# Graph network stack: spline, attention, three convolutions and SAGE neighbour sums

A Trainium2 kernel in raw Bass, and a series of changes to it. Each change is traced through the code, then its result is given.

The kernel runs a spline layer, an attention layer, three convolution layers and a SAGE layer over a graph, with one block of instructions per engine and semaphores between them. In the neighbour sums, sparse edge groups go through one-hot matmuls, while a dense part of the graph is kept in DRAM as uint8 counts and streamed in `NQ` = 13 passes of `NU` = 14 units. For each unit, `load_panels` fills `panel[u % NP]` (seven slots), `turn_dense` on the scalar engine converts it into `counts[u % 2]`, and `dense_unit` on the tensor engine accumulates it into `psC`. `panel_loaded` counts loads by 16, `panel_turned` counts conversions above a start of `LEAD`, and `panel_used` counts consumed units above a start of 1. At the end of a pass `psC` is moved to `quad_sum`, folded into `psE`, and added to the node rows by the vector engine.

## The inputs

The reference program's inputs, by name, type and shape:

~~~text
x: float32 [12500, 64]
src: int32 [200000]
dst: int32 [200000]
edge_attr_3: float32 [200000, 3]
L0_gnn_W: float32 [8, 64, 64]
L0_gnn_root: float32 [64, 64]
L0_gnn_gamma: float32 [64]
L0_gnn_beta: float32 [64]
L1_gnn_W_l: float32 [64, 64]
L1_gnn_W_r: float32 [64, 64]
L1_gnn_att: float32 [64]
L1_gnn_bias: float32 [64]
L2_gnn_W0: float32 [64, 64]
L2_gnn_b0: float32 [64]
L2_gnn_W1: float32 [64, 64]
L2_gnn_b1: float32 [64]
L2_gnn_W2: float32 [64, 64]
L2_gnn_b2: float32 [64]
L3_gnn_W: float32 [64, 128]
L3_gnn_b: float32 [64]
~~~

## The kernel

This version passes the check below. Parts that the changes do not touch are left out, as marked.

~~~python
import concourse.bass as bass
from concourse import mybir
from contextlib import ExitStack
def gnn_stack_kernel(
    nc, x, src, dst, edge_attr, W0, root, gamma, beta, W_l, W_r, att, bias1,
    gW0, gb0, gW1, gb1, gW2, gb2, W3, b3, out,
):
    fp32 = mybir.dt.float32
    bf16 = mybir.dt.bfloat16
    fp32r = mybir.dt.float32r
    i32 = mybir.dt.int32
    u8 = mybir.dt.uint8
    ALU = mybir.AluOpType
    ACT = mybir.ActivationFunctionType
    AX = mybir.AxisListType.X
    P = 128
    N, F = x.shape
    E = src.shape[0]
    D = edge_attr.shape[1]
    KS = W0.shape[0]
    T = (N + P - 1) // P
    TF = N // P
    NR = N - TF * P
    J = 4
    S = 8
    SD = 4
    GE = J * P
    NG = -(-E // (GE * S)) * S
    IT = NG // S
    NB = -(-NG * J // P)
    CH = NB * P
    EB = E // (P * P)
    ER = (E - EB * P * P) // P
    EL = E - EB * P * P - ER * P
    BG = 28
    BC = BG * J
    NBLK = NG // BG
    TG = 7
    NT = T // TG
    TS = 2 * TG
    NS = T // TS
    assert NBLK * BG == NG and NBLK % 2 == 0 and 2 * BG % S == 0 and BG > 2 * S
    assert TS * NS == T and NT % 2 == 0 and KS == 2 ** D and D == 3 and 2 * F == P
    ID = 35
    DC = ID * S * J
    DB = ID * S // (2 * BG)
    SB = 41
    S0 = 1
    NX = 1
    NY = 13
    TWIN = 2
    MANY = 2048
    QT = 4
    QC = QT * P
    NQ = 13
    QROWS = P * T
    UB = 7
    NU = T // UB
    UC = UB * QC
    NP = 7
    CAP = 120
    LEAD = 4
    SI = ID + 1
    QI = 1
    LI = SI + NQ * QI
    NSC = 2 * (NBLK // 2 - S0) + NX + NBLK
    DP = NSC * SB + NY
    FAR = 1 << 24
    JR, JS = 16, 64
    assert DB * 2 * BG == ID * S and DC == DP and LI == IT and NU * UB == T and NU % 2 == 0 and BG <= SB <= 2 * BG
    assert MANY <= TWIN * DC and MANY <= 2048 and MANY + P * DC <= E and (NQ * QROWS + JR) * QC < 2 ** 27 and JR * QC == P * JS and NQ * QROWS % JR == 0 and 2 * UC == 4 * 2 * TG * P and NU == 2 * NP and S * GE >= MANY and P % F == 0
    BIG = 1.0e30
    EPS = 1e-5
    SLOPE = 0.2
    spline_tab = nc.dram_tensor("spline_tab", (T * P, F), fp32).ap()
    gat_tab = nc.dram_tensor("gat_tab", (T * P, 2 * F), fp32).ap()
    sum_tab = nc.dram_tensor("sum_tab", (T * P, 2 * F), fp32).ap()
    dst_rows = nc.dram_tensor("dst_rows", (CH * P,), fp32).ap()
    dense = nc.dram_tensor("dense", ((NQ * QROWS + JR) * QC, 1), u8).ap()
    dense_rows = dense[0:NQ * QROWS * QC, :].rearrange("(q p x) o -> p q (x o)", q=NQ, p=P)
    bounds_dram = nc.dram_tensor("bounds_dram", (NB * P // J * 2,), i32).ap()
    ctx = ExitStack()
    with ctx:
        def sb(name, shape, dt=fp32):
            return ctx.enter_context(nc.sbuf_tensor(name, shape, dt))
        def pb(name, cols):
            return ctx.enter_context(nc.psum_tensor(name, [P, cols], fp32))
        def sem(name):
            return ctx.enter_context(nc.semaphore(name))
        X = sb("X", [P, T * F])
        A = sb("A", [P, T * F])
        RC = T * F + F
        AC = T * F + T * 3 * F // 2 + RC
        with nc.sbuf_tensor("arena", [P, AC], fp32) as arena:
            H = arena[:, 0:T * F]
            Q = arena[:, T * F:AC - RC].bitcast(bf16)
            R = arena[:, AC - RC:AC]
# ... lines 98 to 100 left out
        o = 2 * T * F
        counts = [arena_r[:, o + w * UC:o + (w + 1) * UC] for w in range(2)]
        o += 2 * UC
        quad_sum = arena[:, o:o + QC]
        o += QC
        arena_panels = arena[:, o:o + UC // 2]
        assert o + UC // 2 <= AC
        Xv, Hv, Av, Rv = (a[:, 0:T * F].rearrange("p (t f) -> p t f", f=F) for a in (X, H, A, R))
        srci = sb("srci", [P, max(CH, (NBLK + 1) * BC)], i32)
# ... lines 110 to 203 left out
        SV = 4
# ... lines 205 to 311 left out
        SPLINE, GAT, GCN, SAGE = 0, 1, 2, 5
        G_ROOT, G_GAT, G_SAGE = 0, NT, 2 * NT
        def vec(k, cols=F):
            return vecs[:, k * F:k * F + cols]
        def over_tiles(ap):
            return ap.unsqueeze(1).to_broadcast([P, T, F])
        def over_features(ap):
            return ap.unsqueeze(2).to_broadcast([P, T, F])
        def wait_apart(eng, register, semaphore, target):
            eng.reg_mov(register, target)
            eng.wait_ge(loaded_edges, 16 * 9)
            eng.wait_ge(semaphore, register)
        def group_bounds(eng, i, regs):
            eng.load(regs, bounds[0:1, bass.ds(i * 2 * S, 2 * S)])
        def tiles(eng, regs, s):
            lo = eng.snap(regs[2 * s], min_val=0, max_val=T - 1)
            hi = eng.snap(regs[2 * s + 1], min_val=1, max_val=T)
            return eng.Fori(lo, hi)
        def dense_range(eng, name):
            regs = [eng.alloc_register(f"{name}_dense{k}") for k in range(2)]
            eng.wait_ge(dense_known, 1)
            eng.load(regs, dense_i[0:1, 0:2])
            return (eng.snap(regs[0], min_val=0, max_val=ID), eng.snap(regs[1], min_val=0, max_val=DB))
        def units_before(n):
            return [u for u in range(NU) if u * (QI * S - 1) // NU == n]
        def registers(eng, name, n):
            regs = [eng.alloc_register(f"{name}{k}") for k in range(n)]
            for r in regs:
                eng.reg_mov(r, 0)
            return regs
        def shift(eng, regs, value):
            for k in range(len(regs) - 1, 0, -1):
                eng.reg_mov(regs[k], regs[k - 1])
            eng.reg_mov(regs[0], value)
        def ring(v, back, slots, stride, width=None):
            return bass.ds(((v + (slots - back) % slots) & (slots - 1)) * stride, width or stride)
        def this_visit(eng, visit):
            return eng.snap(visit, min_val=1, max_val=NG * T + LAG)
        LAG = 4
        def piece(a, c):
            return a[:, c * TS:(c + 1) * TS, :]
        @block.sync
        def _(sp):
            sp.wait_ge(raw_clear, 1)
            for raw, lst in ((raw_dst, dst), (raw_src, src)):
                full = EB * P * P
                sp.dma_start(raw[:, 0:EB, :], lst[0:full].rearrange("(b r e) -> r b e", b=EB, r=P)).then_inc(loaded_edges, 16)
                sp.dma_start(raw[0:ER, EB, :], lst[full:full + ER * P].rearrange("(r e) -> r e", e=P)).then_inc(loaded_edges, 16)
                sp.dma_start(raw[ER:ER + 1, EB, 0:EL], lst[full + ER * P:E].rearrange("(r e) -> r e", r=1)).then_inc(loaded_edges, 16)
            ea = edge_attr.rearrange("e d -> (e d)")
            full = EB * P * P * D
            sp.dma_start(raw_att[:, 0:EB, :], ea[0:full].rearrange("(b r e) -> r b e", b=EB, r=P)).then_inc(loaded_edges, 16)
            sp.dma_start(raw_att[0:ER, EB, :], ea[full:full + ER * P * D].rearrange("(r e) -> r e", r=ER)).then_inc(loaded_edges, 16)
            sp.dma_start(raw_att[ER:ER + 1, EB, 0:EL * D], ea[full + ER * P * D:E * D].rearrange("(r e) -> r e", r=1)).then_inc(loaded_edges, 16)
            sp.dma_start(Xv[:, 0:TF, :], x[0:TF * P, :].rearrange("(t p) f -> p t f", p=P)).then_inc(loaded_nodes, 16)
            sp.dma_start(Xv[0:NR, TF, :], x[TF * P:N, :]).then_inc(loaded_nodes, 16)
# ... lines 368 to 374 left out
            for k in range(TWIN + 1):
                for n, lst in enumerate((dst, src)[:1 if k == TWIN else 2]):
                    rows, at = (P, MANY) if k == TWIN else (P - k, k * DC)
                    sp.dma_start(lists[2 * k + n][0:rows, :],
                                 lst[at:at + rows * DC].rearrange("(p c) -> p c", c=DC)).then_inc(lists_loaded, 16)
            def dst_pass():
                with sp.Fori(0, IT) as i:
                    for s in range(S):
                        sp.wait_ge(bc_free[s % SD], i * (S // SD) + (s // SD + 1))
                        row = dst_rows[bass.ds(i * (S * GE) + s * GE, GE)]
                        sp.dma_start(dst_bc[:, s % SD, :],
                                     row.rearrange("(a e) -> a e", a=1).to_broadcast([P, GE])).then_inc(bc_ready[s % SD], 16)
# ... lines 387 to 389 left out
            zeros = stage[:, :].bitcast(u8)
            sp.dma_start(dense[NQ * QROWS * QC:(NQ * QROWS + JR) * QC, :].rearrange("(p x) o -> p (x o)", p=P),
                         zeros[:, 0:JS]).then_inc(zeroed, 16)
            for q in range(NQ):
                for u in range(NU // 2):
                    sp.dma_start(dense_rows[:, q, u * 2 * UC:(u + 1) * 2 * UC], zeros).then_inc(zeroed, 16)
            sp.wait_ge(table_rows, 2)
            rows = gat_tab.rearrange("(t p) (a f) -> p t a f", p=P, a=2)
            for a in range(2):
                sp.dma_start(rows[:, :, a, :], Av).then_inc(table_ready, 16)
            sp.wait_ge(rows_stored, 16)
            dst_pass()
            split_rows = sum_tab.rearrange("(t p) c -> p t c", p=P)
            def store_pieces(before):
                for c in range(NS):
                    sp.wait_ge(piece_split, before + (c + 1))
                    piece = slice(c * TS, (c + 1) * TS)
                    sp.dma_start(split_rows[:, piece, :], pieces_32[:, piece, :]).then_inc(table_ready, 16)
            turned, need = registers(sp, "sp_turned", 2)
            def load_panels():
                with sp.Fori(0, NQ) as q:
                    for u in range(NU):
                        sp.reg_add(need, turned, (u + NP) // 2 + 1 + LEAD - NP)
                        sp.wait_ge(loaded_edges, 16 * 9)
                        sp.wait_ge(panel_turned[(u + 1) % 2], need)
                        sp.dma_start(panel[u % NP].unsqueeze(1),
                                     dense_rows[:, bass.ds(q, 1), u * UC:(u + 1) * UC]).then_inc(panel_loaded[u % NP], 16)
                    sp.reg_add(turned, turned, NP)
            sp.wait_ge(dense_known, 1)
            sp.wait_ge(scattered, 16 + 16 * DP)
            with sp.Fori(0, 3) as layer:
                store_pieces(layer * NS)
                load_panels()
            store_pieces(3 * NS)
            load_panels()
            sp.wait_ge(out_ready, 1)
            sp.dma_start(out[0:TF * P, :].rearrange("(t p) f -> p t f", p=P), Xv[:, 0:TF, :]).then_inc(stored, 16)
            sp.dma_start(out[TF * P:N, :], Xv[0:NR, TF, :]).then_inc(stored, 16)
            sp.wait_ge(stored, 32)
        @block.gpsimd
        def _(pool):
            nc.gpsimd.memset(ident[:, :], 0.0).then_inc(pool_step, 1)
            nc.gpsimd.memset(ones[:, :], 1.0).then_inc(pool_step, 1)
            nc.gpsimd.iota(iota_row[:, :], [[1, P]], base=0, channel_multiplier=0,
                           allow_small_or_imprecise_dtypes=True).then_inc(pool_step, 1)
            nc.gpsimd.iota(tile_base[:, :], [[P, T]], base=0, channel_multiplier=0,
                           allow_small_or_imprecise_dtypes=True).then_inc(pool_step, 1)
            nc.gpsimd.iota(node_no[:, :], [[P, T]], base=0, channel_multiplier=1,
                           allow_small_or_imprecise_dtypes=True).then_inc(pool_step, 1)
            pool.wait_ge(pool_step, 5)
            nc.gpsimd.affine_select(out=ident[:, :], in_=ident[:, :], compare_op=ALU.not_equal, fill=1.0,
# ... lines 441 to 443 left out
            for k in range(1, TWIN):
                nc.gpsimd.affine_select(out=shift_by[k - 1], in_=shift_by[k - 1], compare_op=ALU.not_equal, fill=1.0,
                                        base=k, pattern=[[-1, P]], channel_multiplier=1).then_inc(pool_const, 1)
            pool_count, pool_uses, pool_early, pool_copied, pool_cells, pool_cells_copied = registers(pool, "pool_count", 6)
            def copy_block(half, block):
                pool.reg_add(pool_copied, pool_copied, 1)
                nc.gpsimd.tensor_copy(idx_block[:, half * BC:(half + 1) * BC], srci[:, bass.ds(block * BC, BC)]).then_inc(block_copied, 1)
            def copy_cells(cell, times, half, block):
                pool.reg_add(pool_cells_copied, pool_cells_copied, 2)
                at = slice(half * SB, (half + 1) * SB)
                nc.gpsimd.tensor_copy(cell_block[:, at], cell[:, bass.ds(block * SB, SB)]).then_inc(cells_copied, 1)
                nc.gpsimd.tensor_copy(count_block[:, at], times[:, bass.ds(block * SB, SB)]).then_inc(cells_copied, 1)
            def scatter(c):
                pool.reg_add(pool_cells, pool_cells, 16)
                pool.wait_ge(loaded_edges, 16 * 9)
                pool.wait_ge(cells_copied, pool_cells_copied)
                pool.wait_ge(scattered, pool_cells)
                nc.gpsimd.indirect_dma_start(
                    out=dense, out_offset=bass.IndirectOffsetOnAxis(ap=cell_block[:, c:c + 1], axis=0),
                    in_=count_block[:, c:c + 1], in_offset=None, compute_op=ALU.add,
                ).then_inc(scattered, 16)
            def edge_loop(table, dest, first, last, cells=None):
                block0 = cells[2] if cells else 0
                with pool.Fori(first, last) as i:
                    for h in range(2):
                        for k in range(BG):
# ... lines 470 to 475 left out
                            if s >= LAG:
                                pool.reg_add(pool_count, pool_count, pool_early)
                            pool.wait_ge(loaded_edges, 16 * 9)
                            pool.wait_ge(block_copied, pool_copied)
                            pool.wait_ge(slot_free[s], pool_count)
# ... lines 481 to 496 left out
            copy_cells(cell_a, times_a, 0, 0)
            pool.wait_ge(zeroed, 16 * (1 + NQ * NU // 2))
            pool.wait_ge(cells_copied, 2)
            nc.gpsimd.indirect_dma_start(
# ... lines 501 to 528 left out
        def _(act):
            def bc(v, n=F):
                return v.rearrange("(a f) -> a f", a=1).to_broadcast([P, n])
# ... lines 532 to 546 left out
            def node_step(src_ap, dst_ap, func):
                steps[0] += 1
                act.wait_ge(node_vec, steps[0])
                nc.scalar.activation(dst_ap, src_ap, func).then_inc(node_act, 1)
            def layernorm_steps():
                node_step(R[:, 0:T * F], H[:, :], ACT.Square)
                node_step(s2[:, :], s2[:, :], ACT.Sqrt)
            def split_steps(before):
                act.wait_ge(rows_ready, before + 1)
                for c in range(NS):
                    nc.scalar.activation(piece(pieces_r[:, :, 0, :], c), piece(Rv, c), ACT.Copy).then_inc(high_ready, 1)
            def stage_tiles(parts, first, func=ACT.Copy):
                K = sum(p.shape[2] for p in parts)
                with act.Fori(0, NT // 2) as i:
                    for w in range(2):
                        to = stage[:, w * TG * P:w * TG * P + TG * K].rearrange("p (t k) -> p t k", k=K)
                        act.wait_ge(prod_t, i * 2 + (first + w + 1))
                        at = 0
                        for part in parts:
                            k = part.shape[2]
                            nc.scalar.activation(to[:, :, at:at + k], part[:, bass.ds(i * (2 * TG) + w * TG, TG), :],
                                                 func).then_inc(staged, 1)
                            at += k
# ... lines 570 to 574 left out
            def spline_visit():
                act.reg_add(visit, visit, 1)
                v = this_visit(act, visit)
                act.wait_ge(spline_sum, visit)
                nc.scalar.activation(edge_count[:, ring(v, 1, 4, 1)], psE[:, ring(v, 1, 2, GE, 1)], ACT.Copy)
                nc.scalar.activation(zt, psA[:, ring(v, 1, 2, GE)], ACT.Copy).then_inc(zt_ready, 1)
            with act.Fori(0, IT) as i:
                group_bounds(act, i, regs)
                for s in range(S):
                    with tiles(act, regs, s):
                        spline_visit()
            with act.Fori(0, 2):
                spline_visit()
            node_step(s2[:, :], s2[:, :], ACT.Sqrt)
# ... lines 589 to 595 left out
            stage_tiles([Hv], G_GAT)
            node_step(R[:, 0:T * F], H[:, :].bitcast(fp32r), ACT.Copy)
            act.reg_mov(visit, 0)
            def gat_visit(t):
# ... lines 600 to 603 left out
                for part, rows in ((xr_hi, Hv), (xr_lo, Rv)):
                    nc.scalar.activation(part[:, :].rearrange("p (a f) -> p a f", a=2),
                                         rows[:, bass.ds(t, 1), :].to_broadcast([P, 2, F]), ACT.Copy).then_inc(xr_ready, 1)
                act.wait_ge(pT_ready, visit)
                nc.scalar.activation(prT, psC[:, 0:GE], ACT.Copy).then_inc(pT_moved, 1)
                act.wait_ge(diff_ready, visit)
                c = ring(v, 2, 4, 1)
                nc.scalar.activation(decay[:, c], diff[:, :], ACT.Exp)
                nc.scalar.activation(pr, em, ACT.Exp, bias=neg_max[:, :], accum_out=row_sum[:, c]).then_inc(p_ready, 1)
                nc.scalar.activation(neg, oT32[:, ring(v, 1, 4, GE)], ACT.Copy, bias=-BIG, scale=BIG).then_inc(neg_ready, 1)
            with act.Fori(0, IT) as i:
                group_bounds(act, i, regs)
                for s in range(S):
                    with tiles(act, regs, s) as t:
                        gat_visit(t)
            with act.Fori(0, LAG) as t:
                gat_visit(t)
            layernorm_steps()
            loaded, free, used, folded = registers(act, "act_dense", 4)
            act.reg_mov(used, 1)
            def turn_dense(split):
                act.wait_ge(piece_split, split)
                with act.Fori(0, NQ):
                    for u in range(NU):
                        w, b = u % 2, u % NP
                        if b == 0:
                            act.reg_add(loaded, loaded, 16)
                        if w == 0:
                            act.reg_add(free, free, 1)
                        act.wait_ge(loaded_edges, 16 * 9)
                        act.wait_ge(panel_used[w], free)
                        act.wait_ge(panel_loaded[b], loaded)
                        nc.scalar.activation(counts[w], panel[b], ACT.Copy).then_inc(panel_turned[w], 1)
                    act.reg_add(used, used, NU // 2)
                    act.reg_add(folded, folded, 1)
                    act.wait_ge(loaded_edges, 16 * 9)
                    act.wait_ge(panel_used[1], used)
                    act.wait_ge(dense_folded, folded)
                    nc.scalar.activation(quad_sum, psC, ACT.Copy).then_inc(dense_moved, 1)
            def high_part(layer, c):
                act.wait_ge(rows_made, layer * NT + 2 * (c + 1))
                nc.scalar.activation(piece(pieces_r[:, :, 0, :], c), piece(Rv, c), ACT.Copy).then_inc(high_ready, 1)
            with act.Fori(0, 3) as layer:
                for c in range(NS):
                    for w in range(2):
                        act.wait_ge(tiles_turned, layer * NT + (2 * c + w + 1))
                        nc.scalar.activation(hT[0:F, w * TG * P:(w + 1) * TG * P], ps_turned[w][0:F, 0:TG * P], ACT.Relu,
                                             bias=bias_cur[:, :]).then_inc(tiles_biased, 1)
                    if c > 0:
                        high_part(layer, c - 1)
                high_part(layer, NS - 1)
                turn_dense(layer * NS + NS)
            layernorm_steps()
            split_steps(0)
# ... lines 658 to 661 left out
        def _(pe):
# ... lines 663 to 677 left out
            for a in range(0, DC, 512):
                b = min(a + 512, DC)
                ins = nc.tensor.matmul(psAB[:, a:b], shift_by[0], work[0][:, a:b], start=True, stop=True)
            ins.then_inc(twins_shifted, 1)
            pe.wait_ge(twins_known, 2)
            nc.tensor.matmul(psC[:, 0:4], ones[:, :], bn[:, 0:4], start=True, stop=True).then_inc(twins_shifted, 1)
            pe_count = pe.alloc_register("pe_count")
            def product(K, weights, NW, first, parts=1, staged_before=None):
                with pe.Fori(0, NT // 2) as i:
                    for w in range(2):
                        wait_apart(pe, pe_count, staged, i * (2 * parts) + (staged_before + (w + 1) * parts))
# ... lines 689 to 732 left out
            for n in range(2):
                pe.wait_ge(bn_ask, n + 1)
                nc.tensor.matmul(psC[:, 0:F], ones[:, :], bn[:, n * F:(n + 1) * F], start=True, stop=True).then_inc(bn_sum, 1)
            product(F, w_gat[:, :], 2 * F, G_GAT, staged_before=NT)
            pe.reg_mov(visit, 0)
# ... lines 738 to 741 left out
            def gat_visit(s):
# ... lines 743 to 757 left out
                for j in range(J):
                    ins = nc.tensor.matmul(psA[:, bass.ds((v & 1) * GE + j * P, P)], gath_gat[:, s, j, :], ident[:, :],
                                           start=False, stop=(j == J - 1))
                ins.then_inc(s_ready, 1)
                pe.wait_ge(sT_ready, next_visit)
                pe.wait_ge(gmax_ready, visit)
                nc.tensor.matmul(psB[:, 0:GE], att_mat[:, :], sT[:, ring(v, 1, 2, GE)],
                                 start=True, stop=True).then_inc(e_ready, 1)
                pe.wait_ge(pT_moved, visit)
                pe.wait_ge(att_added, visit)
# ... lines 768 to 772 left out
            def count_sources(i, s):
                pe.wait_ge(marks_ready, i * S + (s + 1))
                if s == 0:
                    pe.wait_ge(most_read, i + 1)
                for j in range(J):
                    ins = nc.tensor.matmul(psE[:, 0:P], marks[:, s % 2, 0, j, :], marks[:, s % 2, 1, j, :],
                                           start=(s == 0 and j == 0), stop=(s == S - 1 and j == J - 1))
                ins.then_inc(marks_used, 1)
            pe.wait_ge(visits_init, 2)
            for first, last, counted in ((0, ID, True), (ID, IT, False)):
                with pe.Fori(first, last) as i:
                    group_bounds(pe, i, regs)
                    for s in range(S):
# ... lines 786 to 788 left out
                        with tiles(pe, regs, s):
                            gat_visit(s)
            with pe.Fori(0, LAG):
                gat_visit(0)
            pe.wait_ge(over_known, 1)
            nc.tensor.matmul(psC[:, 0:4], ones[:, :], over[:, :], start=True, stop=True).then_inc(over_summed, 1)
            pe.reg_mov(visit, 0)
            first, _ = dense_range(pe, "pe")
            landed, turned, moved, added, pieces = registers(pe, "pe_sum", 5)
            pe.reg_mov(turned, LEAD)
            pe.reg_mov(landed, 2 * IT * 16 * J)
            def sum_group(s):
                pe.wait_ge(gathered[s], landed)
                with tiles(pe, regs, s):
                    pe.reg_add(visit, visit, 1)
                    v = this_visit(pe, visit)
                    pe.wait_ge(oh16_ready, visit)
                    for j in range(J):
                        ins = nc.tensor.matmul(psAB[:, ring(v, 0, SV, 512, 2 * F)],
                                               oT[:, (s % SV) * GE + j * P:(s % SV) * GE + (j + 1) * P], gath_sum[:, s, j, :],
                                               start=(j == 0), stop=(j == J - 1))
                    ins.then_inc(sum16_ready, 1)
            def dense_unit(u):
                w = u % 2
                if w == 0:
                    pe.reg_add(turned, turned, 1)
                pe.wait_ge(loaded_edges, 16 * 9)
                if u == 0:
                    pe.wait_ge(piece_split, pieces)
                pe.wait_ge(panel_turned[w], turned)
                for k in range(UB):
                    ins = nc.tensor.matmul(psC, arena_r[:, (u * UB + k) * 2 * F:(u * UB + k + 1) * 2 * F], counts[w][:, k * QC:(k + 1) * QC],
                                           start=(u == 0 and k == 0), stop=(u == NU - 1 and k == UB - 1))
                ins.then_inc(panel_used[w], 1)
            def fold_dense():
                pe.reg_add(moved, moved, 1)
                pe.reg_add(added, added, 1)
                pe.wait_ge(loaded_edges, 16 * 9)
                pe.wait_ge(dense_moved, moved)
                pe.wait_ge(dense_added, added)
                for j in range(QT):
                    at = slice(j * P, (j + 1) * P)
                    ins = nc.tensor.matmul(psE[:, j * F:(j + 1) * F], quad_sum[:, at], fold[:, :], start=True, stop=True)
                ins.then_inc(dense_folded, 1)
            def sum_pass():
                pe.reg_add(pieces, pieces, NS)
                with pe.Fori(first, SI) as i:
                    pe.reg_add(landed, landed, 16 * J)
                    group_bounds(pe, i, regs)
                    for s in range(S):
                        sum_group(s)
                with pe.Fori(0, NQ) as q:
                    for w in range(QI):
                        pe.reg_add(landed, landed, 16 * J)
                        group_bounds(pe, q * QI + (SI + w), regs)
                        for s in range(S):
                            for u in units_before(w * S + s):
                                dense_unit(u)
                            if w * S + s == QI * S - 1:
                                fold_dense()
                            sum_group(s)
            with pe.Fori(0, 3) as layer:
                wait_apart(pe, pe_count, w_ready, layer + 1)
                for c in range(NS):
# ... lines 853 to 857 left out
                    for w in range(2):
# ... lines 859 to 861 left out
                        for k in range(TG):
                            at = w * TG * P + k * P
                            ins = nc.tensor.matmul(ps_product[w][:, k * F:(k + 1) * F], hT[0:F, at:at + P], w_cur[:, :],
                                                   start=True, stop=True)
                        ins.then_inc(tiles_times_w, 1)
                sum_pass()
# ... lines 868 to 870 left out
        def _(dve):
            chain = [0]
            def link(ins):
                chain[0] += 1
                ins.then_inc(link_sem, 1)
                dve.wait_ge(link_sem, chain[0])
            V = nc.vector
# ... lines 878 to 880 left out
            V.memset(raw_att[:, EB, :], 0.0).then_inc(raw_clear, 1)
            dve.wait_ge(loaded_edges, 16 * 9)
            V.tensor_copy(rawf_src, raw_src)
            link(V.tensor_copy(rawf_dst, raw_dst))
# ... lines 885 to 925 left out
            V.memset(A[P - 32:P, 2 * DC:(2 * TWIN + 1) * DC].bitcast(i32), FAR).then_inc(lists_clear, 1)
            for semaphore in slot_free + bc_free + [prod_t, prod_t] + panel_used + LEAD * panel_turned + [dense_added, dense_folded, marks_used, marks_used, most_read]:
                V.engine_nop().then_inc(semaphore, 1)
            asked = [0]
            def ask_act(ins):
                asked[0] += 1
                ins.then_inc(node_vec, 1)
                dve.wait_ge(node_act, asked[0])
            def layernorm_relu(rows=Hv):
                link(V.tensor_reduce(s1[:, :], Xv, AX, ALU.add))
                link(V.tensor_scalar(s1[:, :], s1[:, :], 1.0 / F, None, ALU.mult))
                ask_act(V.tensor_tensor(Rv, Xv, over_features(s1[:, :]), ALU.subtract))
                link(V.tensor_reduce(s2[:, :], Hv, AX, ALU.add))
                ask_act(V.tensor_scalar(s2[:, :], s2[:, :], 1.0 / F, EPS, ALU.mult, ALU.add))
                link(V.reciprocal(s2[:, :], s2[:, :]))
                return V.scalar_tensor_tensor(rows, Rv, 0.0, over_features(s2[:, :]), ALU.max, ALU.mult)
# ... lines 942 to 944 left out
            def free_slot(s):
                V.engine_nop().then_inc(slot_free[s], 1)
# ... lines 947 to 961 left out
            V.tensor_tensor(bad[:, 2:3], d[1][:, 0:1], d[0][:, DC - 1:DC], ALU.is_lt)
            V.tensor_scalar(bad[:, 3:4], d[0][:, DC - 1:DC], float(NQ * QC), None, ALU.is_ge).then_inc(twins_known, 1)
            dve.wait_ge(twins_shifted, 2)
            link(V.tensor_reduce(flag, psC[:, 0:4], AX, ALU.add))
# ... lines 966 to 1008 left out
            def give_back(s):
                free_slot((s - LAG) % S)
# ... lines 1011 to 1034 left out
            def product_steps(first, K, evac):
                with dve.Fori(0, NT // 2) as i:
                    for w in range(2):
                        dve.wait_ge(prod_t, i * 2 + (first + w + 3))
                        V.tensor_copy(hT[0:K, w * TG * P:(w + 1) * TG * P], ps_turned[w][0:K, 0:TG * P]).then_inc(prod_te, 1)
                    for w in range(2):
                        dve.wait_ge(prod_m, i * 2 + (first + w + 1))
                        evac(bass.ds(i * (2 * TG) + w * TG, TG), ps_product[w])
# ... lines 1043 to 1054 left out
            def root_out(tiles, ps):
                at = Av[:, tiles, :]
                V.tensor_tensor(at, at, ps[:, 0:TG * F].rearrange("p (t f) -> p t f", f=F), ALU.add)
# ... lines 1058 to 1078 left out
            def gat_out(tiles, ps):
                ps = ps[:, 0:TG * 2 * F].rearrange("p (t a f) -> p t a f", a=2, f=F)
                V.tensor_copy(Av[:, tiles, :], ps[:, :, 0, :])
                V.tensor_copy(Rv[:, tiles, :], ps[:, :, 1, :])
# ... lines 1083 to 1113 left out
            def gat_visit(t, row):
# ... lines 1115 to 1120 left out
                else:
                    V.tensor_scalar(oT[:, onehot], row, node_no[:, bass.ds(t, 1)], None, ALU.is_equal).then_inc(mask_ready, 1)
                dve.wait_ge(loaded_edges, 16 * 9)
                dve.wait_ge(neg_ready, visit)
                dve.wait_ge(e_ready, visit)
# ... lines 1126 to 1142 left out
            def mark_sources(i, s):
                dve.wait_ge(marks_used, i * S + (s + 1))
                at = bass.ds(i * (S * J) + s * J, J)
                numbers = iota_b.unsqueeze(1).to_broadcast([P, J, P])
                V.tensor_tensor(marks[:, s % 2, 0, :, :], numbers, src_hi[:, at].unsqueeze(2).to_broadcast([P, J, P]), ALU.is_equal)
                V.tensor_tensor(marks[:, s % 2, 1, :, :], numbers, src_lo[:, at].unsqueeze(2).to_broadcast([P, J, P]),
                                ALU.is_equal).then_inc(marks_ready, 1)
            def read_most(i):
                dve.wait_ge(marks_used, i * S + (S + 2))
                V.tensor_reduce(most[:, bass.ds(i, 1)], psE[:, 0:P], AX, ALU.max).then_inc(most_read, 1)
            for first, last, counted in ((0, ID, True), (ID, IT, False)):
                with dve.Fori(first, last) as i:
# ... lines 1155 to 1163 left out
                    if counted:
                        read_most(i)
            with dve.Fori(0, LAG) as t:
                gat_visit(t, None)
            for s in range(LAG):
                give_back(s)
            dve.reg_add(visit, visit, 1)
            dve.wait_ge(loaded_edges, 16 * 9)
            dve.wait_ge(neg_ready, visit)
            link(V.memset(over[:, :], 0.0))
# ... lines 1174 to 1192 left out
            parts = dve.alloc_register("dve_parts")
            dve.reg_mov(parts, 0)
            def add_sum(count, back):
                dve.reg_add(parts, parts, 1)
                u = dve.snap(then[back], min_val=0, max_val=T - 1)
                v = this_visit(dve, count)
                dve.wait_ge(sum16_ready, count)
                dve.wait_ge(sum_added, adds)
                V.tensor_reduce(row_part[:, :], psAB[:, ring(v, SV - 1, SV, 512, 2 * F)].rearrange("p (s f) -> p f s", f=F),
                                AX, ALU.add).then_inc(parts_added, 1)
                dve.wait_ge(parts_added, parts)
                V.tensor_tensor(Av[:, bass.ds(u, 1), :], Av[:, bass.ds(u, 1), :], row_part[:, :].unsqueeze(1),
                                ALU.add).then_inc(sum_added, 1)
                dve.reg_add(adds, adds, 1)
            first, _ = dense_range(dve, "dve")
            (folded,) = registers(dve, "dve_folded", 1)
            dve.reg_mov(folded, 1)
            need = dve.alloc_register("dve_need")
            ends = registers(dve, "dve_ends", SV)
            for r in ends:
                dve.reg_mov(r, SV - 1)
            def sum_groups(i):
                group_bounds(dve, i, regs)
                for s in range(S):
                    col = i * (S * J) + s * J
                    dve.reg_mov(need, ends[SV - 1])
                    with tiles(dve, regs, s) as t:
                        dve.reg_add(visit, visit, 1)
                        shift(dve, then, t)
                        dve.wait_ge(loaded_edges, 16 * 9)
                        dve.wait_ge(sum16_ready, need)
                        V.scalar_tensor_tensor(oT[:, (s % SV) * GE:(s % SV + 1) * GE].rearrange("p (j n) -> p j n", j=J),
                                               iota_row[:, :].unsqueeze(1).to_broadcast([P, J, P]),
                                               tile_base[:, bass.ds(t, 1)],
                                               dstf[:, bass.ds(col, J)].unsqueeze(2).to_broadcast([P, J, P]),
                                               ALU.add, ALU.is_equal).then_inc(oh16_ready, 1)
                        dve.reg_add(need, visit, SV - 1)
                        add_sum(visit, SV - 1)
                    shift(dve, ends, need)
                    give_back(s)
            def add_dense(q):
                dve.reg_add(folded, folded, 1)
                at = Av[:, bass.ds(q * QT, QT), :]
                dve.wait_ge(loaded_edges, 16 * 9)
                dve.wait_ge(dense_folded, folded)
                dve.wait_ge(sum_added, adds)
                V.scalar_tensor_tensor(at, psE[:, 0:QT * F].rearrange("p (t f) -> p t f", f=F), dense_ok[:, 0:1], at,
                                       ALU.mult, ALU.add).then_inc(sum_added, 1)
                V.engine_nop().then_inc(dense_added, 1)
                dve.reg_add(adds, adds, 1)
            def sum_pass():
                V.memset(row_sums[:, :, 0:2 * F], 0.0).then_inc(sum_added, 1)
                dve.reg_add(adds, adds, 1)
                for r in then:
                    dve.reg_mov(r, 0)
                with dve.Fori(first, SI) as i:
                    sum_groups(i)
                with dve.Fori(0, NQ) as q:
                    for w in range(QI):
                        sum_groups(q * QI + (SI + w))
                    add_dense(q)
                for k in range(SV - 1):
                    dve.reg_add(late, visit, k + 1)
                    add_sum(late, SV - 2 - k)
                for s in range(LAG):
                    give_back(s)
            def split_rows(pieces):
                for c in range(NS):
                    dve.wait_ge(high_ready, pieces + (c + 1))
                    V.tensor_tensor(piece(pieces_r[:, :, 1, :], c), piece(Rv, c), piece(pieces_32[:, :, 0:F], c),
                                    ALU.subtract).then_inc(piece_split, 1)
            dve.wait_ge(cells_copied, 2 * (NSC + 1))
            LINKS = 3
            with dve.Fori(0, 3) as layer:
                count = [0]
                def layer_link(ins):
                    count[0] += 1
                    ins.then_inc(layer_sem, 1)
                    dve.wait_ge(layer_sem, layer * LINKS + count[0])
                V.tensor_copy(bias_cur[:, :], bias_cols[:, bass.ds(layer, 1)])
                V.tensor_copy(w_cur[:, :], w_gcn[:, bass.ds(layer * F, F)]).then_inc(w_ready, 1)
                def scale_piece(c):
                    at = slice(c * TS, (c + 1) * TS)
                    V.tensor_tensor(Av[:, at, :], Av[:, at, :], mx[:, at].unsqueeze(2).to_broadcast([P, TS, F]),
                                    ALU.mult).then_inc(tiles_scaled, 1)
                def low_part(c):
                    dve.wait_ge(high_ready, layer * NS + (c + 1))
                    V.tensor_tensor(piece(pieces_r[:, :, 1, :], c), piece(Rv, c), piece(pieces_32[:, :, 0:F], c),
                                    ALU.subtract).then_inc(piece_split, 1)
# ... lines 1282 to 1313 left out
            def sage_out(tiles, ps):
                at = Xv[:, tiles, :]
                V.tensor_tensor(at, at, ps[:, 0:TG * F].rearrange("p (t f) -> p t f", f=F), ALU.add)
            product_steps(G_SAGE, 2 * F, sage_out)
            V.engine_nop().then_inc(out_ready, 1)
_INS = ['x', 'src', 'dst', 'edge_attr_3', 'L0_gnn_W', 'L0_gnn_root', 'L0_gnn_gamma', 'L0_gnn_beta', 'L1_gnn_W_l',
        'L1_gnn_W_r', 'L1_gnn_att', 'L1_gnn_bias', 'L2_gnn_W0', 'L2_gnn_b0', 'L2_gnn_W1', 'L2_gnn_b1', 'L2_gnn_W2',
        'L2_gnn_b2', 'L3_gnn_W', 'L3_gnn_b']
def kernel(**inputs):
# ... lines 1323 to 1328 left out
    for name in _INS:
        a = _np.ascontiguousarray(inputs[name])
        arrays[f"in_{name}_dram"] = a
        args.append(nc.dram_tensor(f"in_{name}_dram", a.shape, _mybir.dt.from_np(a.dtype), kind="ExternalInput").ap())
    out = nc.dram_tensor("out_0_dram", inputs["x"].shape, _mybir.dt.float32, kind="ExternalOutput").ap()
# ... lines 1334 to 1337 left out
~~~

## The check

Each version is built for the chip and then run in the instruction-level simulator with its race detector on. The run must end, and the outputs must be finite and agree with the reference within bounds. A version can fail by a data race (a PSUM bank conflict among them), a semaphore race, a deadlock, NaN or inf, wrong values, a read of memory that it has not written, or a refusal by the build. The simulator fills memory that was never written with NaN and refuses most reads of bytes that still belong to an earlier tile.

## Change 1, to the kernel above

~~~diff
--- before.py
+++ after.py
@@ -59,7 +59,8 @@
     UC = UB * QC
     NP = 7
     CAP = 120
-    LEAD = 4
+    LEAD = 8
+    AT = 5 * QC
     SI = ID + 1
     QI = 1
     LI = SI + NQ * QI
@@ -409,12 +410,12 @@
             def load_panels():
                 with sp.Fori(0, NQ) as q:
                     for u in range(NU):
-                        sp.reg_add(need, turned, (u + NP) // 2 + 1 + LEAD - NP)
+                        sp.reg_add(need, turned, 2 * ((u + NP) // 2 + 1 - NP) + LEAD)
                         sp.wait_ge(loaded_edges, 16 * 9)
                         sp.wait_ge(panel_turned[(u + 1) % 2], need)
                         sp.dma_start(panel[u % NP].unsqueeze(1),
                                      dense_rows[:, bass.ds(q, 1), u * UC:(u + 1) * UC]).then_inc(panel_loaded[u % NP], 16)
-                    sp.reg_add(turned, turned, NP)
+                    sp.reg_add(turned, turned, 2 * NP)
             sp.wait_ge(dense_known, 1)
             sp.wait_ge(scattered, 16 + 16 * DP)
             with sp.Fori(0, 3) as layer:
@@ -633,7 +634,7 @@
                         act.wait_ge(loaded_edges, 16 * 9)
                         act.wait_ge(panel_used[w], free)
                         act.wait_ge(panel_loaded[b], loaded)
-                        nc.scalar.activation(counts[w], panel[b], ACT.Copy).then_inc(panel_turned[w], 1)
+                        nc.scalar.activation(counts[w][:, 0:AT], panel[b][:, 0:AT], ACT.Copy).then_inc(panel_turned[w], 1)
                     act.reg_add(used, used, NU // 2)
                     act.reg_add(folded, folded, 1)
                     act.wait_ge(loaded_edges, 16 * 9)
@@ -1211,7 +1212,18 @@
             ends = registers(dve, "dve_ends", SV)
             for r in ends:
                 dve.reg_mov(r, SV - 1)
-            def sum_groups(i):
+            loaded, free = registers(dve, "dve_panel", 2)
+            def turn_part(u):
+                w, b = u % 2, u % NP
+                if b == 0:
+                    dve.reg_add(loaded, loaded, 16)
+                if w == 0:
+                    dve.reg_add(free, free, 1)
+                dve.wait_ge(loaded_edges, 16 * 9)
+                dve.wait_ge(panel_used[w], free)
+                dve.wait_ge(panel_loaded[b], loaded)
+                V.tensor_copy(counts[w][:, AT:UC], panel[b][:, AT:UC]).then_inc(panel_turned[w], 1)
+            def sum_groups(i, turning=False, again=True):
                 group_bounds(dve, i, regs)
                 for s in range(S):
                     col = i * (S * J) + s * J
@@ -1230,6 +1242,9 @@
                         add_sum(visit, SV - 1)
                     shift(dve, ends, need)
                     give_back(s)
+                    if turning:
+                        for u in units_before((s + 1) % S) if again or s + 1 < S else ():
+                            turn_part(u)
             def add_dense(q):
                 dve.reg_add(folded, folded, 1)
                 at = Av[:, bass.ds(q * QT, QT), :]
@@ -1247,10 +1262,13 @@
                     dve.reg_mov(r, 0)
                 with dve.Fori(first, SI) as i:
                     sum_groups(i)
-                with dve.Fori(0, NQ) as q:
-                    for w in range(QI):
-                        sum_groups(q * QI + (SI + w))
+                for u in units_before(0):
+                    turn_part(u)
+                with dve.Fori(0, NQ - 1) as q:
+                    sum_groups(q + SI, turning=True)
                     add_dense(q)
+                sum_groups(LI - 1, turning=True, again=False)
+                add_dense(NQ - 1)
                 for k in range(SV - 1):
                     dve.reg_add(late, visit, k + 1)
                     add_sum(late, SV - 2 - k)
~~~

The change splits each panel conversion by column at `AT`, between the scalar engine and a new `turn_part` on the vector engine, and rescales `LEAD` and the counts in `load_panels`. Two things are to be checked: whether the `panel_turned[w]` count awaited in `dense_unit` implies both parts of `counts[w]` are written, and whether `need` in `load_panels` implies both engines have read `panel[u % NP]`.

`turn_dense` writes `counts[w][:, 0:AT]`, columns 0 to 2559, and `turn_part` writes `counts[w][:, AT:UC]`, columns 2560 to 3583. Each copy ends in `.then_inc(panel_turned[w], 1)`, so one unit adds two. `LEAD * panel_turned` starts both semaphores at 8. The tensor engine's block starts `turned` at 8 too, but `dense_unit` keeps `pe.reg_add(turned, turned, 1)`, so unit 0 awaits `panel_turned[0]` at 9. Whichever engine finishes first makes the 9; the other makes the 10. The seven matmuls read all 3584 columns of `counts[0]`, so the wait passes with one part possibly unwritten. This is a semaphore race at the first dense unit.

In `load_panels`, unit 7 reuses `panel[0]` with `need` = 2 * (7 + 1 - 7) + 8 = 10, the right total for two readers of unit 0. It holds only if neither engine runs ahead. Once the early matmuls raise `panel_used[0]`, the scalar engine can convert unit 2 and make the 10 alone. That second fault needs a count of 10, so the wait at 9 is met before it.

Verdict: it fails with a semaphore race.

Result: the version failed with a semaphore race.

~~~text
SemaphoreRace: PE (I-11903) waits for semaphore $147 panel_turned0 >= 9, which can be met by Activation (I-7975) (incremented it to 9) and also by DVE (I-16928) (incremented it to 10): on hardware the wait may pass after either.
~~~

## Change 2, to the kernel above

~~~diff
--- before.py
+++ after.py
@@ -60,6 +60,7 @@
     NP = 7
     CAP = 120
     LEAD = 4
+    BY_DVE = (1, 5, 8, 12)
     SI = ID + 1
     QI = 1
     LI = SI + NQ * QI
@@ -630,6 +631,8 @@
                             act.reg_add(loaded, loaded, 16)
                         if w == 0:
                             act.reg_add(free, free, 1)
+                        if u in BY_DVE:
+                            continue
                         act.wait_ge(loaded_edges, 16 * 9)
                         act.wait_ge(panel_used[w], free)
                         act.wait_ge(panel_loaded[b], loaded)
@@ -1211,7 +1214,20 @@
             ends = registers(dve, "dve_ends", SV)
             for r in ends:
                 dve.reg_mov(r, SV - 1)
-            def sum_groups(i):
+            loaded, free = registers(dve, "dve_panel", 2)
+            def turn_part(u):
+                w, b = u % 2, u % NP
+                if b == 0:
+                    dve.reg_add(loaded, loaded, 16)
+                if w == 0:
+                    dve.reg_add(free, free, 1)
+                if u not in BY_DVE:
+                    return
+                dve.wait_ge(loaded_edges, 16 * 9)
+                dve.wait_ge(panel_used[w], free)
+                dve.wait_ge(panel_loaded[b], loaded)
+                V.tensor_copy(counts[w], panel[b]).then_inc(panel_turned[w], 1)
+            def sum_groups(i, turning=False, again=True):
                 group_bounds(dve, i, regs)
                 for s in range(S):
                     col = i * (S * J) + s * J
@@ -1230,6 +1246,9 @@
                         add_sum(visit, SV - 1)
                     shift(dve, ends, need)
                     give_back(s)
+                    if turning:
+                        for u in units_before((s + 1) % S) if again or s + 1 < S else ():
+                            turn_part(u)
             def add_dense(q):
                 dve.reg_add(folded, folded, 1)
                 at = Av[:, bass.ds(q * QT, QT), :]
@@ -1247,10 +1266,13 @@
                     dve.reg_mov(r, 0)
                 with dve.Fori(first, SI) as i:
                     sum_groups(i)
-                with dve.Fori(0, NQ) as q:
-                    for w in range(QI):
-                        sum_groups(q * QI + (SI + w))
+                for u in units_before(0):
+                    turn_part(u)
+                with dve.Fori(0, NQ - 1) as q:
+                    sum_groups(q + SI, turning=True)
                     add_dense(q)
+                sum_groups(LI - 1, turning=True, again=False)
+                add_dense(NQ - 1)
                 for k in range(SV - 1):
                     dve.reg_add(late, visit, k + 1)
                     add_sum(late, SV - 2 - k)
~~~

The change moves the whole conversion of the units in `BY_DVE` from `turn_dense` to a new `turn_part` on the vector engine, called between the groups of the sum pass. Two things are to be checked: whether increments of `panel_turned[w]` from two engines arrive in unit order, and whether each `turn_part` wait can be met by work that does not wait on later vector-engine instructions.

`panel_turned[0]` is raised by the scalar engine for units 0, 2, 4, 6 and 10 and by the vector engine for 8 and 12; `panel_turned[1]` by the vector engine for 1 and 5 and by the scalar engine for the rest. Both functions step `loaded` and `free` before testing `BY_DVE`, so their registers agree. Each copy waits for `panel_used[w]` at `free`, and `panel_used[w]` starts at 1 and gains 1 per unit consumed. Past the first two units, unit u is thus converted only after the matmuls of unit u - 2, which had awaited that unit's increment. Increments arrive in unit order, one per unit.

`units_before(n)` holds units 2n and 2n + 1 for n up to 6 and none for 7. Unit 1 is converted before the loop or after group 7, and units 5, 8 and 12 after groups 1, 3 and 5. Beyond the initial 1, their `panel_used` waits name units 13, 3, 6 and 10, whose matmuls precede `sum_group` 6, 1, 3 and 5. The one-hots of the groups before those are already issued. Of the conversions, their loads await only those of units seven or more earlier. No wait points forward.

Verdict: it passes the check.

Result: the version passed the check.

## Change 3, on top of change 2

This one passes the check and is taken as given; later changes start from it.

~~~diff
--- before.py
+++ after.py
@@ -59,8 +59,8 @@
     UC = UB * QC
     NP = 7
     CAP = 120
-    LEAD = 4
-    BY_DVE = (1, 5, 8, 12)
+    LEAD = 8
+    AT = 5 * QC
     SI = ID + 1
     QI = 1
     LI = SI + NQ * QI
@@ -410,12 +410,12 @@
             def load_panels():
                 with sp.Fori(0, NQ) as q:
                     for u in range(NU):
-                        sp.reg_add(need, turned, (u + NP) // 2 + 1 + LEAD - NP)
+                        sp.reg_add(need, turned, 2 * ((u + NP) // 2 + 1 - NP) + LEAD)
                         sp.wait_ge(loaded_edges, 16 * 9)
                         sp.wait_ge(panel_turned[(u + 1) % 2], need)
                         sp.dma_start(panel[u % NP].unsqueeze(1),
                                      dense_rows[:, bass.ds(q, 1), u * UC:(u + 1) * UC]).then_inc(panel_loaded[u % NP], 16)
-                    sp.reg_add(turned, turned, NP)
+                    sp.reg_add(turned, turned, 2 * NP)
             sp.wait_ge(dense_known, 1)
             sp.wait_ge(scattered, 16 + 16 * DP)
             with sp.Fori(0, 3) as layer:
@@ -631,12 +631,10 @@
                             act.reg_add(loaded, loaded, 16)
                         if w == 0:
                             act.reg_add(free, free, 1)
-                        if u in BY_DVE:
-                            continue
                         act.wait_ge(loaded_edges, 16 * 9)
                         act.wait_ge(panel_used[w], free)
                         act.wait_ge(panel_loaded[b], loaded)
-                        nc.scalar.activation(counts[w], panel[b], ACT.Copy).then_inc(panel_turned[w], 1)
+                        nc.scalar.activation(counts[w][:, 0:AT], panel[b][:, 0:AT], ACT.Copy).then_inc(panel_turned[w], 1)
                     act.reg_add(used, used, NU // 2)
                     act.reg_add(folded, folded, 1)
                     act.wait_ge(loaded_edges, 16 * 9)
@@ -814,7 +812,7 @@
             def dense_unit(u):
                 w = u % 2
                 if w == 0:
-                    pe.reg_add(turned, turned, 1)
+                    pe.reg_add(turned, turned, 2)
                 pe.wait_ge(loaded_edges, 16 * 9)
                 if u == 0:
                     pe.wait_ge(piece_split, pieces)
@@ -1221,12 +1219,10 @@
                     dve.reg_add(loaded, loaded, 16)
                 if w == 0:
                     dve.reg_add(free, free, 1)
-                if u not in BY_DVE:
-                    return
                 dve.wait_ge(loaded_edges, 16 * 9)
                 dve.wait_ge(panel_used[w], free)
                 dve.wait_ge(panel_loaded[b], loaded)
-                V.tensor_copy(counts[w], panel[b]).then_inc(panel_turned[w], 1)
+                V.tensor_copy(counts[w][:, AT:UC], panel[b][:, AT:UC]).then_inc(panel_turned[w], 1)
             def sum_groups(i, turning=False, again=True):
                 group_bounds(dve, i, regs)
                 for s in range(S):
~~~

## Change 4, on top of change 3

~~~diff
--- before.py
+++ after.py
@@ -415,7 +415,7 @@
                         sp.wait_ge(panel_turned[(u + 1) % 2], need)
                         sp.dma_start(panel[u % NP].unsqueeze(1),
                                      dense_rows[:, bass.ds(q, 1), u * UC:(u + 1) * UC]).then_inc(panel_loaded[u % NP], 16)
-                    sp.reg_add(turned, turned, 2 * NP)
+                    sp.reg_add(turned, turned, NP)
             sp.wait_ge(dense_known, 1)
             sp.wait_ge(scattered, 16 + 16 * DP)
             with sp.Fori(0, 3) as layer:
~~~

The change makes `load_panels` advance `turned` by `NP` rather than `2 * NP` after each pass over the units. Two things are to be checked: whether `need` in later passes still implies both engines have read the earlier unit in `panel[u % NP]`, and whether `panel_loaded[b]` still tells `turn_dense` and `turn_part` that `panel[b]` holds their unit.

A pass converts seven units per parity, and each adds two to its `panel_turned`, so the semaphores rise by 14 while `turned` now rises by 7. In the second pass, unit 0 goes to `panel[0]`, last filled with unit 7. Unit 7 is the fourth odd unit, so both readers are done only at 8 + 2 * 4 = 16. `need` is 2 * (3 + 1 - 7) + 8 + 7 = 9.

The load just before, unit 13, awaited `panel_turned[0]` at 2 * (10 + 1 - 7) + 8 = 16, both parts of unit 6. Each engine converts unit 5 ahead of unit 6, so `panel_turned[1]` is by then at least 14 and the 9 is already met. The DMA into `panel[0]` therefore starts with no order against the scalar engine's read of `panel[0][:, 0:AT]` for unit 7. That is a data race on the panel.

`panel_loaded[0]` suffers next. Unit 7 awaits the second load, and that count stays reached while the third load replaces the bytes. It no longer shows which unit the panel holds, but the unordered write comes before any such misreading.

Verdict: it fails with a data race.

Result: the version failed with a data race.

~~~text
RaceCondition: Single-core race (core 0)
WRITE(stage) without proper synchronization with prior op READ(stage) which is Activation instruction #4020, but this WRITE is only synchronized with Activation instructions through #4019. The current op is SDMA packets on HWDGE queue of SP (qSPDynamicHW) engines 0,1,2,3,4,5,6,7,8,9,10,11,12,13,14,15 (#527 on engine 0).
Prior Instruction I-8007 : ACT Activation wait:S[panel_loaded0]>=R[Activation_act_dense0] out=[dt.float32r@arena_r_set+16128:[[22016, 128], [1, 2560]]] in=[dt.uint8@stage_set:[[7168, 128], [1, 2560]], 0, 1, 0] func=ActivationFunctionType.Copy  update:S[panel_turned1]++1
[cut]
~~~
